# A change to a kernel

A Trainium2 kernel in raw Bass. Each change is traced through the code before it is run; then its result is given, and at the end why.

## The inputs

The reference program's inputs, by name, type and shape:

~~~text
x: float32 [32, 56, 128]
ctx_1024: float32 [32, 1500, 128]
mask_BxS2_bk0: bool [32, 1500]
L0_attn_in_proj_w: float32 [512, 128]
L0_attn_A_log: float32 [256, 16]
L0_attn_B_mat: float32 [256, 16]
L0_attn_C_mat: float32 [256, 16]
L0_attn_out_proj_w: float32 [128, 256]
L0_attn_ln_w: float32 [128]
L0_attn_ln_b: float32 [128]
L0_xattn_ln_x_g: float32 [128]
L0_xattn_ln_x_b: float32 [128]
L0_xattn_ln_l_g: float32 [128]
L0_xattn_ln_l_b: float32 [128]
L0_xattn_q_gamma: float32 [64]
L0_xattn_k_gamma: float32 [64]
L0_xattn_W_q: float32 [128, 128]
L0_xattn_W_kv: float32 [128, 256]
L0_xattn_W_out: float32 [128, 128]
L0_xattn_b_out: float32 [128]
L0_ffn_router_w: float32 [8, 128]
L0_ffn_w1: float32 [128, 1024]
L0_ffn_w2: float32 [1024, 128]
L1_attn_norm_scale: float32 [128]
L1_attn_in_proj_w: float32 [128, 512]
L1_attn_in_proj_b: float32 [512]
L1_attn_out_proj_w: float32 [256, 128]
L1_attn_out_proj_b: float32 [128]
L1_attn_dt_in_w: float32 [256, 64]
L1_attn_dt_in_b: float32 [64]
L1_attn_dt_out_w: float32 [64, 256]
L1_attn_dt_out_b: float32 [256]
L1_attn_b_proj_w: float32 [256, 16]
L1_attn_b_proj_b: float32 [16]
L1_attn_c_proj_w: float32 [256, 16]
L1_attn_c_proj_b: float32 [16]
L1_attn_conv_kernel: float32 [4, 256]
L1_attn_conv_bias: float32 [256]
L1_attn_a_log: float32 [256, 16]
L1_attn_d: float32 [256]
L1_attn_dt_bias: float32 [256]
L1_xattn_Wq: float32 [128, 128]
L1_xattn_bq: float32 [128]
L1_xattn_Wkv: float32 [128, 256]
L1_xattn_bkv: float32 [256]
L1_xattn_Wp: float32 [128, 128]
L1_xattn_bp: float32 [128]
L1_ffn_gate_weight: float32 [8, 128]
L1_ffn_e_score_correction_bias: float32 [8]
L1_ffn_gate_proj: float32 [8, 64, 128]
L1_ffn_up_proj: float32 [8, 64, 128]
L1_ffn_down_proj: float32 [8, 128, 64]
~~~

## The kernel

This version passes the check below. Parts that the changes do not touch are left out, as marked.

~~~python
from contextlib import ExitStack, contextmanager
import numpy as np
import concourse.bass as bass
from concourse import mybir
ALU = mybir.AluOpType
ACT = mybir.ActivationFunctionType
F32 = mybir.dt.float32
BF16 = mybir.dt.bfloat16
U8 = mybir.dt.uint8
AX = mybir.AxisListType.X
RMAX = bass.bass_isa.ReduceOp.max
P = 128
B, L, D = 32, 56, 128
T = B * L
T2 = 2 * L
NT = T // T2
NC = 4
CH = T // NC
# ... lines 19 to 21 left out
DS = 16
# ... lines 23 to 36 left out
def wait_apart(eng, sem, count, spare):
    eng.wait_ge(sem, count)
    eng.sem_inc(spare)
# ... lines 40 to 45 left out
    def sb(self, name, shape, dt=F32):
        return self.ctx.enter_context(self.nc.sbuf_tensor(name, shape, dt))
# ... lines 48 to 59 left out
        def sb(name, shape, dt=F32):
            return ctx.enter_context(core.nc.sbuf_tensor(f"{stage}_{name}", shape, dt))
# ... lines 62 to 77 left out
def stage_constants(core):
# ... lines 79 to 86 left out
    zeroed, loaded = core.sem("const_zeroed"), core.sem("const_loaded")
    with nc.Block() as block:
        @block.gpsimd
        def _(pool):
            pool.memset(core.ident[:, :], 0.0).then_inc(zeroed, 1)
# ... lines 92 to 94 left out
            pool.wait_ge(zeroed, 1)
# ... lines 96 to 102 left out
def stage_norm(core, name, project=None, factor=1.0, rms=False, gain=None, shift=None,
# ... lines 104 to 108 left out
    with scope(core, name) as (sb, psum):
# ... lines 110 to 118 left out
        with nc.Block() as block:
# ... lines 120 to 134 left out
            def _(ve):
                def statistics(c):
                    tiles = slice(c * TPC, (c + 1) * TPC)
                    if project:
                        ve.wait_ge(projected.sem, projected(c + 1))
                        ve.scalar_tensor_tensor(z[:, tiles, :], core.x_tm[:, tiles, :], factor,
                                                y[0:T2, c, :].rearrange("p (r d) -> p r d", d=D),
                                                ALU.mult, ALU.add).then_inc(added.sem, 1)
# ... lines 143 to 150 left out
                    if rms:
# ... lines 152 to 154 left out
                        ve.tensor_tensor(mv[:, tiles, 1], mv[:, tiles, 1], offset[:, tiles], ALU.add).then_inc(squared.sem, 1)
# ... lines 156 to 162 left out
                def take(c):
# ... lines 164 to 170 left out
                    else:
                        ve.tensor_scalar(outT(c)[0], outT(c)[1](xt[:, c, 0:CH]), gain, shift, ALU.mult, ALU.add)
# ... lines 173 to 223 left out
NG = INNER * DS // P
CPG = P // DS
# ... lines 226 to 233 left out
def stage_scan(core):
    nc, d = core.nc, core.dram
    with scope(core, "l0s") as (sb, psum):
# ... lines 237 to 248 left out
        eb = sb2("eb", [P, 2, RB // CPG, CPG, DS])
        cexp = sb2("cexp", [P, NG, RB])
        bcol = sb2("bcol", [P, 2, DS])
# ... lines 252 to 269 left out
        with scan_scope, scope(core, "l0rp") as (_, psum2):
# ... lines 271 to 279 left out
            with nc.Block() as block:
                @block.gpsimd
                def _(pool):
# ... lines 283 to 285 left out
                    pool.affine_select(out=mine[:, :], in_=mine[:, :], compare_op=ALU.is_ge, fill=0.0,
                                       base=0, pattern=[[-DS, CPG]], channel_multiplier=1).then_inc(built, 1)
                    pool.wait_ge(built, 3)
                    pool.affine_select(out=mine[:, :], in_=mine[:, :], compare_op=ALU.is_ge, fill=0.0,
                                       base=DS - 1, pattern=[[DS, CPG]], channel_multiplier=-1).then_inc(built, 1)
# ... lines 291 to 296 left out
                def _(act):
                    act.wait_ge(turned, 2)
                    act.activation(cA[:, 0, :], pu[:, 0, 0:NG], ACT.Copy, scale=0.5).then_inc(got, 1)
                    act.activation(cA[:, 1, :], pu[:, 0, NG:2 * NG], ACT.Exp).then_inc(got, 1)
                @block.vector
                def _(ve):
                    ve.wait_ge(loads2, 64)
                    ve.tensor_reduce(spread[:, :], core.ident[:, :].rearrange("p (q c) -> p c q", q=P // RB), AX,
                                     ALU.add).then_inc(spreads, 1)
                    ve.wait_ge(spreads, 1)
                    ve.tensor_copy(core.selector[:, :, :], over(spread[0:96, :].unsqueeze(2), [96, 32, P]))
                    for h in range(2):
                        ve.tensor_tensor(eb[:, h, :, :, :].rearrange("p j i s -> p (j i) s"),
                                         over(spread[:, :].unsqueeze(2), [P, RB, DS]),
                                         over(bcol[:, h, :].unsqueeze(1), [P, RB, DS]), ALU.mult)
# ... lines 312 to 327 left out
            with nc.Block() as block:
# ... lines 329 to 393 left out
                def _(act):
                    def keep(k):
# ... lines 396 to 398 left out
                        act.activation(to, bank, ACT.Copy if k < 8 else ACT.Silu).then_inc(x_kept, 1)
                    def fill(c):
# ... lines 401 to 403 left out
                        for w in range(WAVES):
                            half, j0 = wave(w)
                            for gl in range(4):
# ... lines 407 to 409 left out
                                act.activation(u[:, c % RC, :, :, at:at + 2 * B].rearrange("p t r x -> p (t r) x"),
                                               pu[:, n % NPU, :].rearrange("p (a x) -> p a x", x=2 * B),
                                               ACT.Copy).then_inc(filled, 1)
# ... lines 413 to 421 left out
                    for c in range(NCH):
                        if c < half_way:
                            act.wait_ge(y_made, c + 1)
                            act.activation(yT[:, :, pair_of_chunks(c), :],
                                           py[:, :].rearrange("p (h r x) -> p h r x", h=2, r=2), ACT.Copy).then_inc(y_taken, 1)
# ... lines 427 to 429 left out
                def _(ve):
# ... lines 431 to 440 left out
                    for c in range(NCH):
# ... lines 442 to 444 left out
                        for i in range(TC):
                            t = c * TC + i
                            for r in range(2):
                                if t:
                                    ve.wait_ge(step_done, scanned(t - 1) + r - 1)
                                    prev = state(c, i - 1, r) if i else state(c - 1, TC - 1, r)
                                    ve.scalar_tensor_tensor(state(c, i, r), prev, a_col[:, :], state(c, i, r), ALU.mult,
                                                            ALU.add).then_inc(step_done, 1)
# ... lines 453 to 497 left out
def stage_latents(core, mk, mv_ext, qw, latS, vl, wout, bout, negmask, onehot, xc, ctx_loads):
    nc, d = core.nc, core.dram
    with scope(core, "bq") as (sb, psum):
# ... lines 501 to 525 left out
        with scope(core, "bw") as (sb2, psum2):
# ... lines 527 to 539 left out
            names = "fold mean m mkt mktc qkv taken sq ss root inv unit turned keptq keptk wide lat widened latted gamma masked".split()
# ... lines 541 to 549 left out
            with nc.Block() as block:
# ... lines 551 to 616 left out
                def _(act):
                    def take(c):
                        for n in range(c * TPC, (c + 1) * TPC):
                            act.wait_ge(s["qkv"], n + 1)
                            act.activation(qk[:, n, :, :], ps[:, 1 + n % QB, 0:2 * D].rearrange("p (k d) -> p k d", d=DH),
                                           ACT.Copy).then_inc(s["taken"], 1)
                            act.activation(vl[:, n, :, 0:DH], ps[:, 1 + n % QB, 2 * D:3 * D].rearrange("p (h d) -> p h d", d=DH),
                                           ACT.Copy).then_inc(s["taken"], 1)
# ... lines 625 to 628 left out
                    def keep(c):
                        act.wait_ge(s["turned"], 2 * c + 2)
                        act.activation(kT[:, c * BC:(c + 1) * BC, :].rearrange("p b t -> p (b t)"), ps[:, 5, :],
                                       ACT.Copy).then_inc(s["keptk"], 1)
                    def evict(c):
                        act.wait_ge(s["wide"], 2 * c + 2)
                        act.activation(*wide_out(c, 1), ACT.Copy).then_inc(widened[1], 1)
                        act.wait_ge(s["lat"], c + 1)
                        act.activation(*lat_out(c, 1), ACT.Copy).then_inc(latted[1], 1)
# ... lines 638 to 640 left out
                    act.activation(onehot[:, :, :], over(core.ident[:, 0:B].unsqueeze(2), [P, B, QR]), ACT.Copy)
# ... lines 642 to 644 left out
                    act.activation(mkT[:, :], ps[:, 0, 0:D], ACT.Copy).then_inc(s["mktc"], 1)
# ... lines 646 to 660 left out
                def _(ve):
# ... lines 662 to 672 left out
                    ve.tensor_tensor(mk[:, :], gw[:, 0, :], ps[:, 0, 0:D], ALU.add).then_inc(s["m"], 1)
                    ve.tensor_tensor(mv_ext[:, :, 0:DH], gw[:, 1, :].rearrange("p (h d) -> p h d", h=HB),
                                     ps[:, 0, D:2 * D].rearrange("p (h d) -> p h d", h=HB), ALU.add).then_inc(s["m"], 1)
                    def total(c):
                        ve.wait_ge(s["sq"], c + 1)
                        ve.tensor_reduce(ss[:, c * TPC:(c + 1) * TPC, :], sq[:, c % 2, :, :, :], AX, ALU.add).then_inc(s["ss"], 1)
# ... lines 679 to 710 left out
def stage_context(core, sb, psum, mk, mv_ext, qw, latS, vl, att, negmask, onehot, xc, ctx_loads):
# ... lines 712 to 742 left out
    names = ("const stats spread within lnv rstd shift xc xc_act turned xcT keys sq ss floor lninv inv raw scaled lats "
             "top topT peak diag wide topall subbed probs mix mixT val rden att").split()
# ... lines 745 to 753 left out
    with nc.Block() as block:
# ... lines 755 to 761 left out
        def _(pool):
# ... lines 763 to 774 left out
            def normalise(n):
# ... lines 776 to 782 left out
                pool.tensor_scalar(shift[:, b, :], shift[:, b, :], -0.5, 1.0, ALU.mult, ALU.add).then_inc(s["shift"], 1)
                pool.wait_ge(s["shift"], 2 * n + 2)
                for t in range(KT - KA):
                    last = pool.tensor_scalar(context(n)[:, t, :], context(n)[:, t, :],
                                              rstd[:, b, t:t + 1], shift[:, b, t:t + 1], ALU.mult, ALU.add)
                last.then_inc(s["xc"], 1)
            def moments(n):
# ... lines 790 to 796 left out
                pool.tensor_tensor(total[:, b, :], mean[:, :, 0], mean[:, :, 1], ALU.add)
                pool.tensor_tensor(within[:, b, :], sums[:, :, 0], sums[:, :, 1], ALU.add).then_inc(s["spread"], 1)
# ... lines 799 to 803 left out
                pool.tensor_tensor(within[:, b, :], within[:, b, :], apart[:, b, :], ALU.add).then_inc(s["within"], 1)
            steps(((5, subtract), (1, normalise), (0, moments)))
        @block.vector
        def _(ve):
# ... lines 808 to 848 left out
            def lengths(n):
                if n >= 2:
                    ve.wait_ge(s["lninv"], n - 1)
                for u in range(SUB):
                    ve.wait_ge(s["sq"], n * SUB + u + 1)
                    ve.tensor_reduce(ss[:, n % 2, u * KS:(u + 1) * KS, :], sq[:, (n * SUB + u) % 2, :, :, :], AX,
                                     ALU.add).then_inc(s["ss"], 1)
# ... lines 856 to 859 left out
        def _(act):
            load_tables(nc, act, LN_EXP_TABLES)
            def evict(n, u):
# ... lines 863 to 865 left out
                act.activation(xcT[:, n % 2, u * KS * KP:(u + 1) * KS * KP], pX[:, u, 0:KS * KP],
                               ACT.Copy).then_inc(s["xcT"], 1)
# ... lines 868 to 872 left out
            def take_mix(n):
# ... lines 874 to 878 left out
                act.activation(mixT[:, n % 2, :].rearrange("p (h q) -> p h q", h=HB)[:, :, 0:L],
                               pO[:, mix_at].rearrange("p (h q) -> p h q", h=HB), ACT.Copy).then_inc(s["mixT"], 1)
# ... lines 881 to 887 left out
            def take_latents(n):
# ... lines 889 to 893 left out
                act.activation(sc[0:L, n % 3, KT, :].rearrange("p (h q) -> p h q", h=HB), latS[:, n, :, :],
                               ACT.Copy).then_inc(s["lats"], 1)
# ... lines 896 to 908 left out
            def take_peak(n):
# ... lines 910 to 912 left out
                act.activation(topall[:, n % 2, :], pM[:, wide_at], ACT.Copy).then_inc(s["topall"], 1)
# ... lines 914 to 1012 left out
def rank_below(ve, s, values, earlier, lots, rank, n, limit, out):
# ... lines 1014 to 1020 left out
    ve.tensor_tensor(lots[0], lots[0], lots[1], ALU.add).then_inc(s.sem, 1)
    ve.wait_ge(s.sem, s(4))
    ve.tensor_reduce(rank, lots[0], AX, ALU.add).then_inc(s.sem, 1)
# ... lines 1024 to 1027 left out
def route(ve, chain, built, probs, prob, bias_row, choice, pairs, best, lots, earlier, rank, used, total):
# ... lines 1029 to 1031 left out
    if bias_row is not None:
        ranked = choice[:, :, :]
        ve.tensor_tensor(ranked, prob[:, :, :], over(bias_row[:, :].unsqueeze(1), [T2, NT, E]), ALU.add).then_inc(chain.sem, 1)
        ve.wait_ge(chain.sem, chain(1))
        two = ranked.rearrange("p n (g k) -> p n g k", k=2)
        ve.tensor_tensor(pairs[:, :, :], two[:, :, :, 0], two[:, :, :, 1], ALU.add).then_inc(chain.sem, 1)
# ... lines 1038 to 1045 left out
        ve.tensor_scalar(ranked, ranked, 0.0, None, ALU.add).then_inc(chain.sem, 1)
# ... lines 1047 to 1051 left out
    ve.tensor_reduce(total[:, :], used[:, :, :], AX, ALU.add).then_inc(chain.sem, 1)
    ve.wait_ge(chain.sem, chain(2))
    ve.tensor_scalar(total[:, :], total[:, :], 1e-20, None, ALU.add).then_inc(chain.sem, 1)
# ... lines 1055 to 1060 left out
def stage_weighed(core, name, weights_T, load, products, openings, mixes, project, expert):
# ... lines 1062 to 1070 left out
    with scope(core, name) as (sb, psum):
# ... lines 1072 to 1085 left out
        names = "loads built logits probs projected weighed stats moments roots scales normed".split()
        s = {n: core.sem(f"{name}_{n}") for n in names}
        chain = core.shared("router_chain")
        with nc.Block() as block:
# ... lines 1090 to 1136 left out
            def _(ve):
                route(ve, chain, s["built"], s["probs"], prob, None, None, None, None, lots, earlier, rank, used, total)
                def weigh(n, half, r):
# ... lines 1140 to 1146 left out
                    ve.scalar_tensor_tensor(z[:, n, :], pj[0:T2, (n * HALVES + half) % 4, r * D:(r + 1) * D], used[:, n, own:own + 1],
                                            z[:, n, :] if half or r else core.x_tm[:, n, :], ALU.mult, ALU.add).then_inc(s["weighed"], 1)
# ... lines 1149 to 1231 left out
def stage_experts1(core):
    nc, d = core.nc, core.dram
    PR = E // 2
    HW = P // 2
    UNITS = NC * PR
    def both(r):
        return core.selector[:, :, :].rearrange("k r m -> k (r m)")[:, r * P + HW:(r + 1) * P + HW]
    with scope(core, "f1") as (sb, psum):
# ... lines 1240 to 1257 left out
        split = sb("split", [T2, NT, 96])
# ... lines 1259 to 1265 left out
        py = psum("py", [P, NC, 512])
        names = ("routing loads built logits probs gates ups opened taken mixed cut turned kept wide weighted projected added stats "
                 "moments roots scales normed written").split()
# ... lines 1269 to 1273 left out
        with nc.Block() as block:
# ... lines 1275 to 1288 left out
            def _(pool):
# ... lines 1290 to 1294 left out
                pool.memset(split[:, :, :], 0.0).then_inc(s["built"], 1)
                for n in range(UNITS):
# ... lines 1297 to 1300 left out
            def _(pe):
# ... lines 1302 to 1306 left out
                for n in range(UNITS):
# ... lines 1308 to 1315 left out
                for c in range(NC):
                    for r in range(TPC):
                        last = pe.transpose(py[0:96, c, r * T2:(r + 1) * T2], split[:, c * TPC + r, :], core.ident[0:T2, 0:T2])
                    last.then_inc(s["turned"], 1)
                pe.wait_ge(s["opened"], UNITS)
                pe.wait_ge(s["taken"], UNITS)
# ... lines 1322 to 1337 left out
            def _(act):
# ... lines 1339 to 1341 left out
                for n in range(UNITS):
# ... lines 1343 to 1347 left out
                    act.activation(unit(n)[2], pu[:, 2 + n % 2, 0:CH], ACT.Copy).then_inc(s["taken"], 1)
                for c in range(NC):
                    act.wait_ge(s["turned"], c + 1)
                    act.activation(parts[:, c * CH:(c + 1) * CH], py[0:96, c, 0:CH], ACT.Copy).then_inc(s["kept"], 1)
# ... lines 1352 to 1363 left out
            def _(ve):
# ... lines 1365 to 1369 left out
                def statistics(c):
                    tiles = slice(c * TPC, (c + 1) * TPC)
                    ve.wait_ge(s["projected"], c + 1)
                    ve.tensor_tensor(z[:, tiles, :], core.x_tm[:, tiles, :], py[0:T2, c, :].rearrange("p (r d) -> p r d", d=D),
                                     ALU.add).then_inc(s["added"], 1)
# ... lines 1375 to 1391 left out
                split_exactly(ve, chain, used[:, :, :], low[:, :, :], [split[:, :, 32 * p:32 * p + E] for p in range(3)])
# ... lines 1393 to 1400 left out
def stage_mamba(core):
# ... lines 1402 to 1404 left out
    with scope(core, "m") as (sb, psum):
        col = sb("col", [P, H2, 12])
        alog = sb("alog", [P, H2, DS])
# ... lines 1408 to 1414 left out
        with scope(core, "mi") as (sb2, _):
# ... lines 1416 to 1441 left out
            with nc.Block() as block:
                @block.sync
                def _(sp):
                    for p in range(3):
                        for k, w in enumerate(("b", "c")):
                            at = slice(32 * p + DS * k, 32 * p + DS * (k + 1))
# ... lines 1448 to 1458 left out
            names = "neg zero bias pu ur conv u pr r pd e low_e squares pbc bc".split()
# ... lines 1460 to 1467 left out
            with scope(core, "mip") as (_, psum2), nc.Block() as block:
                ps = psum2("ps", [P, 8, 512])
                @block.gpsimd
                def _(pool):
                    pool.tensor_scalar(bout[:, :], bout[:, :], 0.5, None, ALU.mult).then_inc(s["bias"], 1)
                    pool.wait_ge(s["bias"], 1)
                    pool.tensor_tensor(core.x_tm[:, :, :], core.x_tm[:, :, :], over(bout[:, :].unsqueeze(1), [T2, NT, D]),
                                       ALU.add)
# ... lines 1476 to 1508 left out
                            act.activation(pre[:, h, c * BC:(c + 1) * BC, 3:TP],
                                           ps[:, k % 8, 0:CH].rearrange("p (b t) -> p b t", t=L), ACT.Identity,
                                           bias=col[:, h, BIAS_U:BIAS_U + 1]).then_inc(s["ur"], 1)
                        else:
                            act.activation(sz[:, h, cols], ps[:, k % 8, 0:CH], ACT.Silu,
                                           bias=col[:, h, BIAS_Z:BIAS_Z + 1]).then_inc(s["ur"], 1)
                    for h in range(H2):
                        act.wait_ge(s["conv"], 4 * (h + 1))
                        act.activation(u[:, h, :], e1[:, h, :], ACT.Silu, bias=col[:, h, CONV_B:CONV_B + 1]).then_inc(s["u"], 1)
                    for c in range(NC):
                        act.wait_ge(s["pr"], c + 1)
                        act.activation(dtr[:, c * CH:(c + 1) * CH], ps[0:R, c, 0:CH], ACT.Identity, bias=dtb[:, :]).then_inc(s["r"], 1)
                    for k in range(H2 * NC):
                        h, c = k // NC, k % NC
                        act.wait_ge(s["neg"], k + 1)
                        act.activation(e1[:, h, c * CH:(c + 1) * CH], e1[:, h, c * CH:(c + 1) * CH],
                                       ACT.Exp).then_inc(s["e"], 1)
                    act.activation(alog[:, :, :], alog[:, :, :], ACT.Exp)
                    for h in range(H2):
                        act.wait_ge(s["low_e"], h + 1)
                        for m, (scale_of, _, out) in enumerate(quadratics):
                            act.activation(out[:, h, :], e1[:, h, :], ACT.Square, bias=roots[:, m:m + 1],
                                           scale=scale_of).then_inc(s["squares"], 1)
                    for c in range(NC):
                        act.wait_ge(s["pbc"], c + 1)
                        act.activation(bc[:, c * CH:(c + 1) * CH], ps[0:96, 4 + c, 0:CH], ACT.Tanh, bias=bcb[:, :]).then_inc(s["bc"], 1)
                @block.vector
                def _(ve):
                    ve.memset(pre[:, :, :, 0:3], 0.0).then_inc(s["zero"], 1)
                    for m in range(2):
                        ve.memset(roots[:, m:m + 1], centres[m]).then_inc(s["zero"], 1)
                    ve.tensor_tensor(ubias[:, :], col[:, :, DT_B], col[:, :, DT_B2], ALU.add).then_inc(s["zero"], 1)
                    for h in range(H2):
                        out = e1[:, h, :].rearrange("p (b t) -> p b t", t=L)
                        ve.wait_ge(s["ur"], (h + 1) * NC)
                        ve.tensor_scalar(out, pre[:, h, :, 0:L], col[:, h, TAP:TAP + 1], None, ALU.mult).then_inc(s["conv"], 1)
                        for k in range(1, 4):
                            ve.wait_ge(s["conv"], 4 * h + k)
                            ve.scalar_tensor_tensor(out, pre[:, h, :, k:k + L], col[:, h, TAP + k:TAP + k + 1], out,
                                                    ALU.mult, ALU.add).then_inc(s["conv"], 1)
                    ve.wait_ge(s["zero"], 4)
                    ve.wait_ge(s["u"], 2)
                    for k in range(H2 * NC):
                        h, c = k // NC, k % NC
                        ve.wait_ge(s["pd"], k + 1)
                        ve.tensor_scalar(e1[:, h, c * CH:(c + 1) * CH], ps[:, k, 0:CH], ubias[:, h:h + 1], 0.0,
                                         ALU.add, ALU.min).then_inc(s["neg"], 1)
                    for h in range(H2):
                        ve.wait_ge(s["e"], (h + 1) * NC)
                        ve.tensor_scalar(e1[:, h, :], e1[:, h, :], DT_TOP, None, ALU.min).then_inc(s["low_e"], 1)
                    for h in range(H2):
                        ve.wait_ge(s["low_e"], h + 1)
                        ve.scalar_tensor_tensor(dt[:, h, :], e1[:, h, :], real_root, e1[:, h, :], ALU.subtract,
                                                ALU.mult).then_inc(chain.sem, 1)
                    for m, (_, rest, square) in enumerate(quadratics):
                        for h in range(H2):
                            ve.wait_ge(s["squares"], 2 * h + m + 1)
                            ve.wait_ge(chain.sem, chain(2 * m + h + 1))
                            ve.scalar_tensor_tensor(dt[:, h, :], square[:, h, :], rest, dt[:, h, :], ALU.add,
                                                    ALU.mult).then_inc(chain.sem, 1)
                    for h in range(H2):
                        ve.wait_ge(chain.sem, chain(5 + h))
                        ve.tensor_scalar(dt[:, h, :], dt[:, h, :], -0.001, -0.1, ALU.min, ALU.max)
                    chain.base += 6
                    ve.wait_ge(s["bc"], NC)
                    for p in range(3):
                        ve.tensor_copy(low[:, :], bc[:, :]).then_inc(chain.sem, 1)
                        ve.wait_ge(chain.sem, chain(1))
                        ve.tensor_copy(bc3[32 * p:32 * p + 32, :], low[32 * p:32 * p + 32, :])
                        chain.base += 1
                        if p < 2:
                            for q in range(p + 1, 3):
                                one = slice(32 * q, 32 * q + 32)
                                ve.tensor_tensor(bc[one, :], bc[one, :], low[one, :], ALU.subtract).then_inc(chain.sem, 1)
                            chain.base += 2 - p
                            ve.wait_ge(chain.sem, chain(0))
        gT = sb("gT", [P, H2, T])
        dtu = sb("dtu", [P, H2, T])
        NU = 6
        h_in = sb("h_in", [P, NU, CH])
# ... lines 1589 to 1600 stand in the diff
            py = psum2("py", [P, 2, 512])
            @block.tensor
            def _(pe):
                def wide_b(n):
                    _, _, st, cols = unit(n)
                    if n >= 2:
                        pe.wait_ge(s["bcopied"], n - 1)
                    pe.matmul(pb[:, n % 2, 0:CH], core.selector[:, st, :], bc3[:, cols],
                              start=True, stop=True).then_inc(s["wideb"], 1)
# ... lines 1610 to 1621 stand in the diff
                              stop=(st == DS - 1)).then_inc(s["summed"], 1)
# ... lines 1623 to 1641 stand in the diff
                    pool.wait_ge(s["bcopied"], n + 1)
                    if n >= NU:
# ... lines 1644 to 1649 stand in the diff
            @block.scalar
            def _(act):
                def copy_b(n):
                    act.wait_ge(s["wideb"], n + 1)
                    if n >= NU:
                        act.wait_ge(s["db"], n - NU + 1)
                    act.activation(bs[:, n % NU, :], pb[:, n % 2, 0:CH], ACT.Copy).then_inc(s["bcopied"], 1)
                act.wait_ge(s["zeroed"], 1)
                copy_b(0)
                copy_b(1)
                for n in range(UNITS):
                    _, half, st, cols = unit(n)
                    if n >= 2:
                        act.wait_ge(s["scan"], n - 1)
                    act.activation(da[:, n % 2, 0:CH].rearrange("p (b t) -> p b t", t=L)[:, :, 1:L],
                                   dt[:, half, cols].rearrange("p (b t) -> p b t", t=L)[:, :, 1:L],
# ... lines 1666 to 1671 stand in the diff
                for half in range(H2):
                    ve.scalar_tensor_tensor(dtu[:, half, :], dt[:, half, :], -1.0, u[:, half, :], ALU.mult,
                                            ALU.mult).then_inc(s["dtu"], 1)
                def readout(n):
                    ve.wait_ge(s["scan"], n + 1)
                    ve.wait_ge(s["widec"], n + 1)
                    if n >= NU:
                        ve.wait_ge(s["summed"], n - NU + 1)
                    ve.tensor_tensor(hc[:, n % NU, :], hs[:, n % NU, :], pc[:, n % 2, 0:CH], ALU.mult).then_inc(s["hc"], 1)
                def skip(g):
                    _, half, _, cols = unit(g * DS)
                    ve.wait_ge(s["summed"], (g + 1) * DS)
                    ve.scalar_tensor_tensor(gT[:, half, cols], u[:, half, cols], col[:, half, SKIP:SKIP + 1],
                                            py[:, g % 2, 0:CH], ALU.mult, ALU.add).then_inc(s["out"], 1)
# ... lines 1686 to 1694 stand in the diff
                readout(UNITS - 1)
                skip(UNITS // DS - 1)
        def project(pe, n, out):
            for h in range(H2):
                last = pe.matmul(out, gT[:, h, n * T2:(n + 1) * T2], wout[:, h, :], start=(h == 0), stop=(h == H2 - 1))
            return last
        stage_norm(core, "mn", project=project, factor=2.0, outT=by_batch(core.xT))
def log1p_factors(top):
    e = top * (0.5 - 0.5 * np.cos(np.pi * (np.arange(400) + 0.5) / 400))
    poly = np.polynomial.polynomial.polyfit(e, np.log1p(e) / e, 5)
    roots = np.polynomial.polynomial.polyroots(poly)
    real = [float(x.real) for x in roots if abs(x.imag) < 1e-9]
    pairs = [x for x in roots if x.imag > 1e-9]
    assert len(real) == 1 and len(pairs) == 2 and poly[-1] < 0
    a = float(-poly[-1]) ** 0.25
    return real[0], [(a, float(-x.real) * a, float(x.imag * a) ** 2) for x in pairs]
def heads_to_features(core, name, att, aT, bias, out_bias):
    nc = core.nc
    moved, took = core.shared("h_moved"), core.shared("h_took")
    with scope(core, name) as (_, psum), nc.Block() as block:
        ps = psum("ps", [P, 2, 512])
        @block.tensor
        def _(pe):
            for b in range(B):
                g, r = b // 4, b % 4
                if g >= 2 and r == 0:
                    pe.wait_ge(took.sem, took(2 * (g - 1)))
                last = pe.transpose(ps[0:64, g % 2, r * P:(r + 1) * P], att[:, b, :], core.ident[:, :])
                if r == 3:
                    last.then_inc(moved.sem, 1)
        @block.gpsimd
        def _(pool):
            pool.tensor_tensor(core.x_tm[:, :, :], core.x_tm[:, :, :], over(out_bias[:, :].unsqueeze(1), [T2, NT, D]), ALU.add)
        @block.vector
        def _(ve):
            for g in range(B // 4):
                ve.wait_ge(moved.sem, moved(g + 1))
                for h in range(2):
                    dst = aT[h * 64:(h + 1) * 64, g * 4 * L:(g + 1) * 4 * L].rearrange("p (b t) -> p b t", t=L)
                    src = ps[0:64, g % 2, :].rearrange("p (b h t) -> p h b t", b=4, h=2)[:, h, :, 0:L]
                    if bias is None:
                        ve.tensor_copy(dst, src).then_inc(took.sem, 1)
                    else:
                        ve.tensor_scalar(dst, src, bias[:, h:h + 1], None, ALU.add).then_inc(took.sem, 1)
    moved.base += B // 4
    took.base += 2 * (B // 4)
H1, DH1 = 16, 8
LP = 64
RG = 4
HR = H1 // RG
NPR = B // 2
def stage_causal(core):
    nc, d = core.nc, core.dram
    with scope(core, "c") as (sb, psum):
        wp = sb("wp", [P, D])
        bp = sb("bp", [T2, D])
        bv = sb("bv", [P, T2])
        aT = sb("aT", [P, T])
        with scope(core, "cl") as (sb2, psum2):
            wqkv = sb2("wqkv", [D, 3, D])
            bqk = sb2("bqk", [D, 2])
            cT = sb2("cT", [D, T])
            qT = sb2("qT", [D, B, LP])
            vblk = sb2("vblk", [P, B, H1 // 2, RB])
            onesb = sb2("onesb", [P, 2, RB])
            bv2 = sb2("bv2", [P, 2])
            head = sb2("head", [D, H1])
            head4 = sb2("head4", [D, HR])
            causal = sb2("causal", [P, L])
            kblk = sb2("kblk", [D, B, HR, L])
            kbias = sb2("kbias", [D, HR])
            sc = sb2("sc", [P, 3, H1, LP])
            top = sb2("top", [P, 2, H1])
            pT = sb2("pT", [P, 2, H1 // 2, P])
            rden = sb2("rden", [P, 2, B // NPR, L])
            loads, built, pre, zeroed, spread, taken, taken_last = (core.sem(f"cl_{x}") for x in ("loads", "built", "pre", "zeroed", "spread", "taken", "taken_last"))
            def pair_at(cg, k):
                return (2 * (cg % 2) + k) * 2 + cg // 2
            with scope(core, "cq") as (_, psum3), nc.Block() as block:
                ps = psum3("ps", [P, 8, 512])
# ... lines 1775 to 1824 left out
                def values(eng, copy, i):
                    rows = slice(i * LP, i * LP + L)
                    for g in range(B // VB):
                        eng.wait_ge(pre, 2 * NC + g + 1)
# ... lines 1829 to 1835 left out
                def _(act):
# ... lines 1837 to 1847 left out
                    act.wait_ge(zeroed, 1)
                    values(act, lambda o, x: act.activation(o, x, ACT.Copy), 1)
                @block.vector
                def _(ve):
                    ve.memset(vblk[:, 0:B // 2, :, :], 0.0).then_inc(zeroed, 1)
                    ve.memset(qT[:, :, L:LP], 0.0)
                    ve.memset(onesb[:, :, :], 0.0).then_inc(zeroed, 1)
                    ve.wait_ge(zeroed, 2)
# ... lines 1856 to 1859 left out
                    ve.tensor_reduce(head4[:, :].rearrange("p (q i) -> p q i", i=2),
                                     head[:, :].rearrange("p (r i q) -> p q i r", i=2, q=2), AX, ALU.add).then_inc(spread, 1)
# ... lines 1862 to 1866 left out
                    for c in range(NC - 1):
                        ve.wait_ge(pre, c + 1)
                        for x in range(HR):
                            to, of = keys_at(c, x)
                            last = ve.tensor_scalar(to, of, bqk[:, 1:2], head4[:, x:x + 1], ALU.add, ALU.mult)
# ... lines 1872 to 1874 left out
            names = "raw masked top less probs turned pT val lnden rden att constant bias".split()
            s = {n: core.sem(f"cl_{n}") for n in names}
            SCALE = 1.0 / float(np.sqrt(DH1))
            with scope(core, "clp") as (_, psum3), nc.Block() as block:
# ... lines 1879 to 1882 left out
                def _(pool):
# ... lines 1884 to 1888 left out
                    pool.tensor_tensor(core.x_tm[:, :, :], core.x_tm[:, :, :], over(bp[:, :].unsqueeze(1), [T2, NT, D]),
                                       ALU.add)
# ... lines 1891 to 1938 left out
                def _(act):
# ... lines 1940 to 1950 left out
                    def evict(n):
                        for g in range(2):
# ... lines 1953 to 1955 left out
                            act.activation(pT[:, n % 2, 4 * g:4 * g + 4, :].rearrange("p x q -> p (x q)"), pT2[:, g, :],
                                           ACT.Copy).then_inc(s["pT"], 1)
# ... lines 1958 to 1966 left out
                def _(ve):
                    def mask(n):
# ... lines 1969 to 1971 left out
                        ve.tensor_tensor(sc[:, n % 3, :, 0:L].rearrange("p (r h) t -> p r h t", r=RG),
                                         pA[:, :, 0:HR * L].rearrange("p r (h t) -> p r h t", h=HR),
                                         over(causal[:, :].unsqueeze(1).unsqueeze(1), [P, RG, HR, L]), ALU.add).then_inc(s["masked"], 1)
# ... lines 1975 to 1983 left out
                    for k in range(NPR + 2):
# ... lines 1985 to 1987 left out
                        if k == 0:
                            ve.wait_ge(s["constant"], 1)
                            ve.tensor_tensor(bp[:, :], bp[:, :], pO[0:T2, 1, bias_at], ALU.add).then_inc(s["bias"], 1)
# ... lines 1991 to 2047 left out
~~~

## The check

Each version is built for the chip and then run in the instruction-level simulator with its race detector on. The run must end, and the outputs must be finite and agree with the reference within bounds. A version can fail by a data race, a semaphore race, a deadlock, NaN or inf, wrong values, a read of memory that it has not written, or a refusal by the build. The simulator fills memory that was never written with NaN and refuses most reads of bytes that still belong to an earlier tile.

## Change 1, to the kernel above

~~~diff
--- before.py
+++ after.py
@@ -1589,12 +1589,29 @@
         hs = sb("hs", [P, NU, CH])
         hc = sb("hc", [P, NU, CH])
         bs = sb("bs", [P, NU, CH])
+        cs = sb("cs", [P, 2, CH])
         UNITS = NC * H2 * DS
-        names = "bcopied dtu decay zeroed wideb widec db scan hc summed out".split()
+        names = "bcopied dtu decay zeroed wideb widec db scan hc hc_pool ccopied summed out".split()
         s = {n: core.sem(f"ms_{n}") for n in names}
         def unit(n):
             g, st = n // DS, n % DS
             return g // H2, g % H2, st, slice((g // H2) * CH, (g // H2 + 1) * CH)
+        OWN, AHEAD = (3, 8, 13), 3
+        owned = [n for n in range(UNITS) if n % DS in OWN]
+        def by_pool(n):
+            return sum(1 for m in owned if m <= n)
+        def by_vector(n):
+            return n + 1 - by_pool(n)
+        def row_read(eng, n):
+            if n in owned:
+                eng.wait_ge(s["ccopied"], by_pool(n))
+            else:
+                eng.wait_ge(s["hc"], by_vector(n))
+        def read_out(eng, n):
+            if n in owned:
+                eng.wait_ge(s["hc_pool"], by_pool(n))
+            else:
+                eng.wait_ge(s["hc"], by_vector(n))
         with scope(core, "msp") as (_, psum2), nc.Block() as block:
             pb, pc = psum2("pb", [P, 2, 512]), psum2("pc", [P, 2, 512])
             da = psum2("da", [P, 2, 512])
@@ -1610,12 +1627,12 @@
                 def wide_c(n):
                     _, _, st, cols = unit(n)
                     if n >= 2:
-                        pe.wait_ge(s["hc"], n - 1)
+                        row_read(pe, n - 2)
                     pe.matmul(pc[:, n % 2, 0:CH], core.selector[:, DS + st, :], bc3[:, cols],
                               start=True, stop=True).then_inc(s["widec"], 1)
                 def add(n):
                     g, st = n // DS, n % DS
-                    pe.wait_ge(s["hc"], n + 1)
+                    read_out(pe, n)
                     if st == 0 and g >= 2:
                         pe.wait_ge(s["out"], g - 1)
                     pe.matmul(py[:, g % 2, 0:CH], core.ident[:, :], hc[:, n % NU, :], start=(st == 0),
@@ -1623,19 +1640,25 @@
                 for n in range(3):
                     wide_b(n)
                 wide_c(0)
-                for n in range(UNITS + 2):
+                for n in range(UNITS + 3):
                     if n + 3 < UNITS:
                         wide_b(n + 3)
                     if n + 1 < UNITS:
                         wide_c(n + 1)
-                    if n >= 2:
-                        add(n - 2)
+                    if n >= 3:
+                        add(n - 3)
             @block.gpsimd
             def _(pool):
                 def gated(g):
                     k, half, _, cols = unit(g * DS)
                     pool.wait_ge(s["out"], g + 1)
                     pool.tensor_tensor(gT[:, half, cols], gT[:, half, cols], sz[:, half, cols], ALU.mult)
+                def readout(n):
+                    pool.wait_ge(s["scan"], n + 1)
+                    pool.wait_ge(s["ccopied"], by_pool(n))
+                    if n >= NU:
+                        pool.wait_ge(s["summed"], n - NU + 1)
+                    pool.tensor_tensor(hc[:, n % NU, :], hs[:, n % NU, :], cs[:, by_pool(n) % 2, :], ALU.mult).then_inc(s["hc_pool"], 1)
                 pool.wait_ge(s["dtu"], 2)
                 for n in range(UNITS):
                     _, half, _, cols = unit(n)
@@ -1644,6 +1667,8 @@
                         pool.wait_ge(s["scan"], n - NU + 1)
                     pool.tensor_tensor(h_in[:, n % NU, :], dtu[:, half, cols], bs[:, n % NU, :],
                                        ALU.mult).then_inc(s["db"], 1)
+                    if n - AHEAD in owned:
+                        readout(n - AHEAD)
                     if n % DS == 8 and n >= DS:
                         gated(n // DS - 1)
                 gated(UNITS // DS - 1)
@@ -1666,6 +1691,11 @@
                                    ACT.Exp, scale=alog[:, half, st:st + 1]).then_inc(s["decay"], 1)
                     if n + 2 < UNITS:
                         copy_b(n + 2)
+                    if n in owned:
+                        act.wait_ge(s["widec"], n + 1)
+                        if by_pool(n) > 2:
+                            act.wait_ge(s["hc_pool"], by_pool(n) - 2)
+                        act.activation(cs[:, by_pool(n) % 2, :], pc[:, n % 2, 0:CH], ACT.Copy).then_inc(s["ccopied"], 1)
             @block.vector
             def _(ve):
                 ve.memset(da[:, :, 0:CH:L], 0.0).then_inc(s["zeroed"], 1)
@@ -1686,9 +1716,11 @@
                 for n in range(UNITS):
                     ve.wait_ge(s["decay"], n + 1)
                     ve.wait_ge(s["db"], n + 1)
+                    if n - NU in owned:
+                        ve.wait_ge(s["hc_pool"], by_pool(n - NU))
                     ve.tensor_tensor_scan(hs[:, n % NU, :], da[:, n % 2, 0:CH], h_in[:, n % NU, :], 0.0, ALU.mult,
                                           ALU.add).then_inc(s["scan"], 1)
-                    if n:
+                    if n and n - 1 not in owned:
                         readout(n - 1)
                     if n % DS == 3 and n >= DS:
                         skip(n // DS - 1)
~~~

### Trace

1. The hunks in order.
- Setup hunk: adds the SBUF tile `cs` [P, 2, CH], semaphores `hc_pool` and `ccopied`, the set `owned` (n % 16 in 3, 8, 13), `AHEAD` = 3, the counters `by_pool` and `by_vector`, and the helpers `row_read` and `read_out`.
- PE `wide_c`/`add`: the waits become `row_read(pe, n - 2)` and `read_out(pe, n)`, touching `pc`, `hc`, `py`.
- PE loop: `UNITS + 3` trips, with `add(n - 3)`.
- Pool: a new `readout(n)` reading `hs` and `cs` and writing `hc`, called in the loop as `readout(n - AHEAD)`.
- Scalar: a copy of `pc[:, n % 2]` into `cs` for owned units, incrementing `ccopied`.
- Vector: a wait on `hc_pool` before the scan, and `readout(n - 1)` skipped for owned units.

2. Constants. `UNITS = NC * H2 * DS`, with NC = 4 and DS = 16. The loop `for k in range(H2 * NC)` with `ps[:, k, 0:CH]` over eight banks fits H2 = 2, so UNITS = 128. Whatever H2 is, UNITS is a multiple of 16. CH = 1792 / 4 = 448, so `cs` takes 2 * 448 * 4 = 3584 bytes per partition. The total of the scope cannot be formed from the printed lines.

3. Counters. `by_pool(3)` = 1, `by_pool(8)` = 2, `by_pool(13)` = 3, `by_pool(19)` = 4. `by_vector(2)` = 3, `by_vector(4)` = 4, `by_vector(15)` = 13. Vector's `hc` increments come only from non-owned units in order, so `by_vector(n)` is the exact count after a non-owned n. `hc` has one incrementing engine, `hc_pool` has Pool alone, and `ccopied` has Scalar alone. No wait can be met by a foreign increment.

4. `pc` banks. Can PE overwrite a row that is still being read? `wide_c(5)` writes bank 1, last filled by unit 3. `row_read(pe, 3)` waits `ccopied` >= 1, which Scalar's copy of `pc[:, 1]` increments on completion. `wide_c(6)` waits `hc` >= `by_vector(4)` = 4, Vector's readout of unit 4. Each bank has exactly one reader per unit, and that reader waits `widec` n + 1. The two engines therefore never meet in one bank, which matters because the Trainium skill's PSUM page says such a meeting raises an error rather than a stall.

5. Engine legality. Pool must not touch PSUM, as the same page states. Pool's `readout` reads `hs` and `cs` and writes `hc`, all from `sb(...)`, hence SBUF. Scalar reads PSUM `pc` and writes SBUF, which is allowed.

6. `cs` slots. Slots by count: unit 3 uses 1, unit 8 uses 0, unit 13 uses 1. At unit 13, `by_pool` = 3 > 2, so Scalar waits `hc_pool` >= 1, meaning Pool has finished reading unit 3's slot. Pool reads after `ccopied` >= `by_pool(n)`. Both directions are ordered.

7. `hs` and `hc` slots. Scan 9 writes `hs` slot 3, which Pool reads for unit 3; the added line waits `hc_pool` >= `by_pool(3)` = 1. `hc` slot 3 is rewritten at unit 9 by Vector, after `summed` >= 4; PE's `add(3)` was itself gated on `hc_pool` >= 1. Pool writing slot 8 % 6 = 2 waits `summed` >= 3, so the earlier Vector write and the PE read are both behind it. These close.

8. Could the middle of the loop jam? Take unit 19. Scalar at n = 19 waits `widec` >= 20, which is `wide_c(19)` in PE trip 18. That needs Vector's readout of 17, done in Vector trip 18. Vector trip 19 runs `skip(0)`, which waits `summed` >= 16, that is `add(15)`, in PE trip 18 under the new lag. PE trip 18 needs `wide_b(21)`, waiting `bcopied` >= 20, and Scalar issues `copy_b(19)` in trip 17. `add(13)` in PE trip 16 needs `hc_pool` >= 3, and Pool supplies it at n = 16, since 16 - 3 = 13. Pool at n = 16 needs `bcopied` >= 17 from Scalar trip 14, `scan` >= 14 and `ccopied` >= 3, none of which lies behind PE trip 16. The middle flows.

9. The last trips. Owned units of the last group (112 to 127) are 115, 120 and 125. Is each of them read out? Pool's loop line stands as `for n in range(UNITS):`, so n ends at 127. `if n - AHEAD in owned:` fires at n = 118 for 115 and n = 123 for 120. For 125 it needs n = 128, which the loop never reaches; at n = 127 the test is on 124, not owned.

10. Does anything after the loop supply unit 125? The diff prints the line right after it, `gated(UNITS // DS - 1)`, and no readout comes before it. On Vector, trip 126 tests `n - 1 not in owned` with n - 1 = 125, so Vector skips it as well. The tail `readout(UNITS - 1)` covers 127 alone. Nobody writes `hc` for 125 and `hc_pool` ends at 23.

11. Following the consumer. PE runs 131 trips, and trip 128 calls `add(125)`. `read_out(pe, 125)` waits `hc_pool` >= `by_pool(125)` = 3 * 8 = 24. The count stops at 23, so PE waits for ever. `add(126)` and `add(127)` sit behind it, leaving `summed` at 125.

12. The others at that point. Vector finishes its loop with `readout(126)` in the last trip, does `readout(127)` (which needs `summed` >= 122, already met), then `skip(7)` waits `summed` >= 128. Pool's `gated(7)` waits `out` >= 8, which `skip(7)` would give. PE waits on Pool's missing increment, Vector on PE, and Pool on Vector. No other line increments `hc_pool`.

13. Does anything fail sooner? PE's loop covers every `add`, and the new wait in the Vector scan last matters for n - 6 = 120 at n = 126 (`hc_pool` >= 23), which Pool meets at n = 123. Steps 4 to 8 left no race. Lines 1644 to 1649 appear in the diff's context, so no unseen line lies in the deciding place.

14. Weighing. The slot and bank handoffs hold through the run, but the three-unit lag of Pool's readout has no trip for the last owned unit. The missing increment is certain on every schedule, and no earlier fault was found. The forecast is a hang near the end of the scan, with PE, Vector and Pool each waiting.

Verdict before the run: it deadlocks (chance of passing: 2 in 100).

### Result

The version deadlocked.

~~~text
DeadlockException: Deadlock detected!
simulate(): machine quiescent with 19 timeline(s) still parked — deadlock:
  Core 0: PE is stuck at I-12081 (Matmult, kernel.py:1638): ms_hc_pool (Sem140) is 23 and must be >= 24. Everything found on this core that adds to it has run; PL I-12559 (TensorTensor, kernel.py:1661) is the last in program order.
  Core 0: DVE is stuck at I-14117 (TensorScalarPtr, kernel.py:1714): ms_summed (Sem142) is 125 and must be >= 128. PE I-12081 (Matmult, kernel.py:1638) would add 1, but PE is stuck at it; 2 more instructions would add to it.
  Core 0: PL is stuck at I-12573 (TensorTensor, kernel.py:1655): ms_out (Sem143) is 7 and must be >= 8. DVE I-14117 (TensorScalarPtr, kernel.py:1714) would add 1, but DVE is stuck at it.
  Core 0: ACT is stuck at I-14123 (EventSemaphore, just before kernel.py:190): barrier_Pool_Activation_PE_DVE_SP_release (Sem97) is 0 and must be >= 1. PL I-14132 (EventSemaphore) would add 4, but comes 4 instructions after
~~~

## Trying a fix

Steps 9 to 11 found it: PE's `add(125)` wants `ms_hc_pool` 24 and has 23, since Pool's lagged readout never reaches unit 125. The repair issues it after Pool's loop and before `gated(UNITS // DS - 1)`, which itself depends on it.

~~~diff
--- before.py
+++ after.py
@@ -1672,4 +1672,7 @@
                     if n % DS == 8 and n >= DS:
                         gated(n // DS - 1)
+                for n in range(UNITS - AHEAD, UNITS):
+                    if n in owned:
+                        readout(n)
                 gated(UNITS // DS - 1)
             @block.scalar
~~~

The tail tests units 125 to 127 and reads out only 125, so `hc_pool` ends at 24. Its waits are `scan` 126, `ccopied` 24 and `summed` 120, all reached without `add(125)`. PE then carries `summed` to 128, Vector's `skip(7)` gives `out` 8, and `gated(7)` follows. No tile or semaphore is added. What remains is the chance that the hang hid a wrong value or a later fault, which the handoffs make unlikely. Chance of passing: 94 in 100.

The patched version passed the check.

The run confirms the missing increment: with the tail loop the check passes, though the patched version was not run on a chip. The patch cures the fault and takes back no line of the change; Pool now issues all 24 of its read-outs. The printed code shows no other lagged loop left without its drain.

## Why change 1 failed

A wait needs increments that add up to its count, and a loop that lags its index must run on, or be drained, until the last item that is waited for has had its trip. The rule comes from the code. Before the change Vector's lag of one was drained by the tail `readout(UNITS - 1)`, and PE's lag of two by its `UNITS + 2` trips. A chip would hang too (not run); the hang-debugging page of the Trainium skill lists unsatisfiable semaphore waits among the usual causes.

The trace in hindsight. The forecast was right. Step 9 decided it, with the words "which the loop never reaches"; steps 10 to 12 followed the consequence through the three waiting engines, and the message prints their counts. Step 2 inferred H2 = 2 from the bank index, since the definition is left out; the count awaited at `add(125)`, three owned units in each of eight groups, bears that inference out. The doubt in step 8, whether the middle of the loop jams, is settled for the simulator: 125 sums completed. The slot handoffs of steps 6 and 7 also stand in the patched version, which passed.

To carry over. When a loop does work with a lag, check that the last lagged items still get a trip, either in the loop or in a drain after it, and that the final count of the semaphore reaches the largest count waited for.
